# A change to a kernel

A Trainium2 kernel in Tile for eight cores. Each change is traced through the code before it is run; then its result is given, and at the end why.

## The reference

~~~python
import numpy as np
import jax
import jax.numpy as jnp
def _softmax(x, axis=-1):
    return jax.nn.softmax(x, axis=axis)
def _gelu(x):
    return jax.nn.gelu(x, approximate=True)
def _silu(x):
    return jax.nn.silu(x)
def _sigmoid(x):
    return jax.nn.sigmoid(x)
def _layernorm(x, axis=-1, eps=1e-05):
    m = jnp.mean(x, axis=axis, keepdims=True)
    v = jnp.var(x, axis=axis, keepdims=True)
    return (x - m) / jnp.sqrt(v + eps)
def _scatter_add(tgt, idx, src, axis=0):
    return tgt.at[idx].add(src)
def _segment_sum(src, seg, n):
    return jax.ops.segment_sum(src, seg, n)
kernel_name = 'mk_adaln_ffn_d1_seqx_r2_6b2e8a'
def setup_float32(seed: int=0):
    np.random.seed(seed)
    _w = jnp.asarray
    def _rec_inputs():
        import jax
        import jax.numpy as jnp
        _rk = jax.random.key(0)
        x = -0.000125 + 0.9999 * jax.random.normal(jax.random.fold_in(_rk, 1), (32, 128, 2048), jnp.float32)
        _lenS = 128 - jax.random.randint(jax.random.fold_in(_rk, 7), (32,), 0, max(1, 128 // 4) + 1, jnp.int32)
        _lenS2 = 128 - jax.random.randint(jax.random.fold_in(_rk, 8), (32,), 0, max(1, 128 // 4) + 1, jnp.int32)
        cond_128 = 0.0061147 + 1.02565 * jax.random.normal(jax.random.fold_in(_rk, 11), (32, 128), jnp.float32)
        return (x, cond_128)
    x, cond_128 = _rec_inputs()
    def _L0_cond_setup():
        import jax, jax.numpy as jnp
        import numpy as np
        K = 8
        T = 1.0
        D_EMBD = 128
        IN_C = 128
        OUT_C = 128
        BS = 32
        H = 2048
        HID = 128
        key = jax.random.key(0)
        ks = jax.random.split(key, 10)
        s = lambda fan_in: 1.0 / np.sqrt(fan_in)
        return {'x': jax.random.normal(ks[0], (BS, IN_C, H), dtype=jnp.float32), 'embedding': jax.random.normal(ks[1], (BS, D_EMBD), dtype=jnp.float32), 'W0': jax.random.normal(ks[2], (D_EMBD, HID), dtype=jnp.float32) * s(D_EMBD), 'b0': jnp.zeros((HID,), dtype=jnp.float32), 'W1': jax.random.normal(ks[3], (HID, HID), dtype=jnp.float32) * s(HID), 'b1': jnp.zeros((HID,), dtype=jnp.float32), 'W2': jax.random.normal(ks[4], (HID, K), dtype=jnp.float32) * s(HID), 'b2': jnp.zeros((K,), dtype=jnp.float32), 'weight': jax.random.normal(ks[5], (K, OUT_C, IN_C, 1), dtype=jnp.float32) * s(IN_C), 'bias_k': jax.random.normal(ks[6], (K, OUT_C), dtype=jnp.float32) * 0.1}
    _L0_cond_all = _L0_cond_setup()
    _L0_cond_in = {k: v for k, v in _L0_cond_all.items() if k in ('W0', 'b0', 'W1', 'b1', 'W2', 'b2', 'weight', 'bias_k')}
    del _L0_cond_all
    def _L0_ffn_setup():
        import jax, jax.numpy as jnp
        import numpy as np
        @jax.custom_vjp
        def ste_sign(w):
            return jnp.sign(w)
        def _ste_fwd(w):
            return (jnp.sign(w), w)
        def _ste_bwd(w, g):
            mask = ((w > -1) & (w < 1)).astype(g.dtype)
            return (g * mask,)
        ste_sign.defvjp(_ste_fwd, _ste_bwd)
        key = jax.random.key(0)
        k = jax.random.split(key, 6)
        B, S, H, O, E = (4, 1024, 2048, 2048, 8)
        return {'x': jax.random.normal(k[0], (B, S, H), dtype=jnp.float32), 'weight': jax.random.normal(k[1], (O, H), dtype=jnp.float32) * 0.02, 'bias': jax.random.normal(k[2], (O,), dtype=jnp.float32) * 0.02, 'gate_w': jax.random.normal(k[3], (E, H), dtype=jnp.float32) * 0.02, 'in_channel_scale': jax.random.normal(k[4], (E, H), dtype=jnp.float32), 'out_channel_scale': jax.random.normal(k[5], (E, O), dtype=jnp.float32)}
    _L0_ffn_all = _L0_ffn_setup()
    _L0_ffn_in = {k: v for k, v in _L0_ffn_all.items() if k in ('weight', 'bias', 'gate_w', 'in_channel_scale', 'out_channel_scale')}
    del _L0_ffn_all
    return {'x': x, 'cond_128': cond_128, 'L0_cond_W0': _L0_cond_in['W0'], 'L0_cond_b0': _L0_cond_in['b0'], 'L0_cond_W1': _L0_cond_in['W1'], 'L0_cond_b1': _L0_cond_in['b1'], 'L0_cond_W2': _L0_cond_in['W2'], 'L0_cond_b2': _L0_cond_in['b2'], 'L0_cond_weight': _L0_cond_in['weight'], 'L0_cond_bias_k': _L0_cond_in['bias_k'], 'L0_ffn_weight': _L0_ffn_in['weight'], 'L0_ffn_bias': _L0_ffn_in['bias'], 'L0_ffn_gate_w': _L0_ffn_in['gate_w'], 'L0_ffn_in_channel_scale': _L0_ffn_in['in_channel_scale'], 'L0_ffn_out_channel_scale': _L0_ffn_in['out_channel_scale']}
def reference_float32(x, cond_128, L0_cond_W0, L0_cond_b0, L0_cond_W1, L0_cond_b1, L0_cond_W2, L0_cond_b2, L0_cond_weight, L0_cond_bias_k, L0_ffn_weight, L0_ffn_bias, L0_ffn_gate_w, L0_ffn_in_channel_scale, L0_ffn_out_channel_scale):
    import jax
    import jax.numpy as jnp
    def _L0_cond_ref(x, embedding, W0, b0, W1, b1, W2, b2, weight, bias_k):
        import jax, jax.numpy as jnp
        import numpy as np
        K = 8
        T = 1.0
        D_EMBD = 128
        IN_C = 128
        OUT_C = 128
        BS = 32
        H = 2048
        HID = 128
        h = jax.nn.gelu(embedding @ W0 + b0, approximate=False)
        h = jax.nn.gelu(h @ W1 + b1, approximate=False)
        att = jax.nn.softmax((h @ W2 + b2) / T, axis=-1)
        agg_w = jnp.einsum('bk,koi->boi', att, weight[..., 0])
        agg_b = att @ bias_k
        out = jnp.einsum('boi,bih->boh', agg_w, x) + agg_b[:, :, None]
        return out
    def _L0_ffn_ref(x, weight, bias, gate_w, in_channel_scale, out_channel_scale):
        import jax, jax.numpy as jnp
        import numpy as np
        @jax.custom_vjp
        def ste_sign(w):
            return jnp.sign(w)
        def _ste_fwd(w):
            return (jnp.sign(w), w)
        def _ste_bwd(w, g):
            mask = ((w > -1) & (w < 1)).astype(g.dtype)
            return (g * mask,)
        ste_sign.defvjp(_ste_fwd, _ste_bwd)
        B, S, H = x.shape
        xf = x.reshape(-1, H)
        router_logits = xf @ gate_w.T
        routing = jax.nn.softmax(router_logits.astype(jnp.float32), axis=1).astype(x.dtype)
        in_scale = routing @ in_channel_scale
        out_scale = routing @ out_channel_scale
        wb = ste_sign(weight)
        out = xf * in_scale @ wb.T * out_scale + bias
        return out.reshape(B, S, -1)
    x = x + _L0_ffn_ref(_L0_cond_ref(x, cond_128, L0_cond_W0, L0_cond_b0, L0_cond_W1, L0_cond_b1, L0_cond_W2, L0_cond_b2, L0_cond_weight, L0_cond_bias_k), L0_ffn_weight, L0_ffn_bias, L0_ffn_gate_w, L0_ffn_in_channel_scale, L0_ffn_out_channel_scale)
    return x
_drawn_inputs = setup_float32
def setup_float32(seed=0):
    import zlib
    import numpy as np
    out = dict(_drawn_inputs(seed))
    spreads = {'L0_cond_b0': (0.0, 0.1), 'L0_cond_b1': (0.0, 0.1), 'L0_cond_b2': (0.0, 0.1)}
    factors = {'L0_ffn_bias': 6.988}
    for name, (base, spread) in spreads.items():
        noise = np.random.default_rng([zlib.crc32(name.encode()), seed]).standard_normal(out[name].shape)
        drawn = base * np.exp(spread * noise) if base else spread * noise
        out[name] = jnp.asarray(drawn.astype(out[name].dtype))
    for name, factor in factors.items():
        out[name] = (out[name] * factor).astype(out[name].dtype)
    return out
def setup_inputs():
    return {k: jnp.asarray(v).astype(jnp.bfloat16) for k, v in setup_float32(0).items()}
def reference(**inputs):
    out = reference_float32(**{k: v.astype(jnp.float32) for k, v in inputs.items()})
    return jax.tree.map(lambda v: v.astype(jnp.bfloat16), out)
~~~

## The kernel

This version passes the check below.

~~~python
import concourse.bass as bass
import concourse.tile as tile
from concourse import mybir
from concourse.masks import make_identity
from concourse.libnrt import PhysicalAddress
from concourse.kernels.custom_comms.operand import get_peer_info
from concourse.replica_groups import logical_to_physical_core_id
from contextlib import ExitStack
BF = mybir.dt.bfloat16
F32 = mybir.dt.float32
ACTF = mybir.ActivationFunctionType
ALU = mybir.AluOpType
AX = mybir.AxisListType
CORES = ("core_a", "core_b", "hbm")
def input_shard_spec():
    return {
        "x": (CORES, None, None),
        "cond_128": (CORES, None),
    }
def kernel(tc, ins, outs):
    nc = tc.nc
    out = outs[0].rearrange("b o h -> (b o) h")
    P = 128
    NB = 4
    H = 2048
    HC = H // P
    NJ = 4
    JW = 512
    SL = JW // 8
    E = 8
    NR = NJ * NB
    ND = 7
    G = 16
    x = ins["x"]
    W = ins["L0_ffn_weight"].rearrange("(j r q) h -> j r q h", j=NJ, r=8)
    PE, POOL = mybir.EngineType.PE, mybir.EngineType.Pool
    with ExitStack() as ctx:
        const = ctx.enter_context(tc.tile_pool(name="const", bufs=1))
        work = ctx.enter_context(tc.tile_pool(name="work", bufs=2))
        ps_z = ctx.enter_context(tc.tile_pool(name="ps_z", bufs=2, space=bass.MemoryType.PSUM))
        ps_s = ctx.enter_context(tc.tile_pool(name="ps_s", bufs=2, space=bass.MemoryType.PSUM))
        ps_m = ctx.enter_context(tc.tile_pool(name="ps_m", bufs=2, space=bass.MemoryType.PSUM))
        recv = const.tile([P, 7, NR - ND, JW], BF, name="recv")
        rx = nc.dram_tensor("rx_rounds", [7, ND, P, JW], BF)
        wt = const.tile([P, NJ, 8, HC * SL], BF, name="wt")
        wts = const.tile([P, NJ, HC, SL], BF, name="wts")
        cc = ctx.enter_context(tc.collective(replica_groups=[list(range(8))], sems=NJ + NR,
                                             shared_outs=[recv[:], rx[:], wt[:]]))
        sched = ExitStack()
        sched.enter_context(tc.manual_schedule(engines={PE, POOL}))
        def ctile(shape, dt, name):
            return const.tile(shape, dt, name=name)
        def column(v):
            return v.rearrange("(d o) -> d o", o=1)
        embT = ctile([P, NB], BF, "embT")
        W0 = ctile([P, P], BF, "W0")
        W1 = ctile([P, P], BF, "W1")
        W2 = ctile([P, E], BF, "W2")
        b01 = ctile([P, 2], BF, "b01")
        b01f = ctile([P, 2], F32, "b01f")
        warm = ctile([P, 2], F32, "warm")
        b2Pf = ctile([P, 1], F32, "b2Pf")
        b2 = ctile([P, E], BF, "b2")
        wkP = ctile([P, E, P], BF, "wkP")
        bkP = ctile([P, P], BF, "bkP")
        wn = ctile([P, H], BF, "wn")
        xs = [ctile([P, H], BF, f"x{b}") for b in range(NB)]
        fb = ctile([P, H], BF, "fb")
        sc = ctile([P, H], BF, "sc")
        ident = ctile([P, P], BF, "ident")
        ones = ctile([P, P], BF, "ones")
        nc.vector.memset(b01f[:], 0.0)
        nc.vector.memset(sc[:], 0.0)
        nc.vector.memset(bkP[:], 0.0)
        nc.vector.memset(ones[:], 1.0 / G)
        nc.sync.dma_start(out=embT[:], in_=ins["cond_128"].rearrange("b d -> d b"),
                          allow_slow_non_contiguous=True)
        nc.scalar.dma_start(out=W0[:], in_=ins["L0_cond_W0"][:, :])
        nc.sync.dma_start(out=b01[:, 0:1], in_=column(ins["L0_cond_b0"]), allow_slow_non_contiguous=True)
        nc.scalar.dma_start(out=W1[:], in_=ins["L0_cond_W1"][:, :])
        nc.scalar.activation(warm[:], b01f[:], ACTF.Gelu)
        nc.scalar.dma_start(out=b01[:, 1:2], in_=column(ins["L0_cond_b1"]), allow_slow_non_contiguous=True)
        nc.scalar.dma_start(out=W2[:], in_=ins["L0_cond_W2"][:, :])
        pid = nc.sync.partition_id()
        def load_w(j):
            k = j % 2
            nc.sync.dma_start(out=wn[k * SL:(k + 1) * SL, :],
                              in_=W[j, bass.ds(pid, 1), :, :].rearrange("r q h -> (r q) h"))
        load_w(0)
        nc.sync.dma_start(out=wkP[:], in_=ins["L0_cond_weight"].rearrange("k (g e) i u -> (k g) e (i u)", e=E))
        for hf in range(2):
            nc.sync.dma_start(out=xs[0][:, hf * 1024:(hf + 1) * 1024], in_=x[0, :, hf * 1024:(hf + 1) * 1024])
        load_w(1)
        make_identity(nc, ident[:])
        nc.gpsimd.dma_start(out=b2[:], in_=ins["L0_cond_b2"].rearrange("(o k) -> o k", o=1).broadcast_to([P, E]))
        nc.gpsimd.dma_start(out=bkP[:].rearrange("(k g) o -> k g o", g=G)[:, 0, :], in_=ins["L0_cond_bias_k"][:, :])
        nc.gpsimd.dma_start(out=sc[96:96 + E, :], in_=ins["L0_ffn_gate_w"][:, :])
        nc.gpsimd.dma_start(out=sc[0:E, :], in_=ins["L0_ffn_in_channel_scale"][:, :])
        nc.gpsimd.dma_start(out=sc[32:32 + E, :], in_=ins["L0_ffn_in_channel_scale"][:, :])
        nc.gpsimd.dma_start(out=sc[64:64 + E, :], in_=ins["L0_ffn_out_channel_scale"][:, :])
        rpad, rT, rTo = [], [], []
        for i in range(2):
            rpad.append(ctile([P, 4, 32], BF, f"rpad{i}"))
            nc.gpsimd.memset(rpad[i][:], 0.0)
        for b in range(NB):
            rT.append(ctile([P, P], BF, f"rT{b}"))
            rTo.append(ctile([P, P], BF, f"rTo{b}"))
            nc.gpsimd.memset(rTo[b][:], 0.0)
        nc.vector.tensor_copy(b01f[:], b01[:])
        W2r = ctile([P, E, G], BF, "W2r")
        nc.vector.tensor_copy(W2r[:], W2[:].unsqueeze(2).broadcast_to([P, E, G]))
        mask = ctile([P, G], BF, "mask")
        maskf = ctile([P, G], F32, "maskf")
        nc.vector.reduce_sum(maskf[:], ident[:].rearrange("p (k g) -> p g k", g=G), axis=AX.X)
        nc.vector.tensor_copy(mask[:], maskf[:])
        b2k = ctile([P, E], F32, "b2k")
        nc.vector.reduce_sum(b2k[:], ident[:].rearrange("p (k g) -> p k g", g=G), axis=AX.X)
        nc.vector.tensor_tensor(b2k[:], b2k[:], b2[:], ALU.mult)
        nc.vector.reduce_sum(b2Pf[:], b2k[:], axis=AX.X)
        def mtile(name):
            return ps_m.tile([P, 2, 512], F32, name=name, tag="m")
        def stile(name, shape, dt):
            return ps_s.tile(shape, dt, name=name, tag="s")
        h1p = mtile("h1p")
        nc.tensor.matmul(h1p[:, 0, 0:NB], W0[:], embT[:], start=True, stop=True)
        h1 = ctile([P, NB], BF, "h1")
        nc.scalar.activation(h1[:], h1p[:, 0, 0:NB], ACTF.Gelu, bias=b01f[:, 0:1])
        h2p = mtile("h2p")
        nc.tensor.matmul(h2p[:, 0, 0:NB], W1[:], h1[:], start=True, stop=True)
        h2 = ctile([P, NB], BF, "h2")
        nc.scalar.activation(h2[:], h2p[:, 0, 0:NB], ACTF.Gelu, bias=b01f[:, 1:2])
        attp = mtile("attp")
        for b in range(NB):
            nc.tensor.matmul(attp[:, 0, b * E:(b + 1) * E], h2[:, b:b + 1].broadcast_to([P, P]), W2[:],
                             start=True, stop=True)
        nc.tensor.matmul(attp[:, 1, 0:NB], W2r[:].rearrange("p k g -> p (k g)"), h2[:], start=True, stop=True)
        lg = ctile([P, NB, E], F32, "lg")
        nc.vector.tensor_tensor(lg[:], attp[:, 0, 0:NB * E].rearrange("p (b k) -> p b k", k=E),
                                b2[:].unsqueeze(1).broadcast_to([P, NB, E]), ALU.add)
        mx = ctile([P, NB], F32, "mx")
        nc.vector.reduce_max(mx[:], lg[:], axis=AX.X)
        lgT = ctile([P, NB], F32, "lgT")
        nc.vector.scalar_tensor_tensor(lgT[:], attp[:, 1, 0:NB], b2Pf[:, 0:1], mx[:], op0=ALU.add, op1=ALU.subtract)
        exT = ctile([P, NB], BF, "exT")
        nc.scalar.activation(exT[:], lgT[:], ACTF.Exp)
        sel = ctile([P, NB, G], BF, "sel")
        nc.vector.tensor_tensor(sel[:], mask[:].unsqueeze(1).broadcast_to([P, NB, G]),
                                exT[:].unsqueeze(2).broadcast_to([P, NB, G]), ALU.mult)
        def transpose_w(j):
            k = j % 2
            wp = stile("wp", [P, HC, SL], BF)
            for c in range(HC):
                nc.tensor.transpose(wp[:, c, :], wn[k * SL:(k + 1) * SL, c * P:(c + 1) * P],
                                    ident[k * SL:(k + 1) * SL, k * SL:(k + 1) * SL])
            nc.scalar.activation(wts[:, j], wp[:], ACTF.Sign)
        def gather_w(j):
            cc.remote_dma_broadcast_einops(wt[:, j], wts[:, j].rearrange("p c q -> p (c q)"),
                                           remote_sem=cc.sems[j], repeat="R p f -> S p R f")
            cc.wait_inc(cc.sems[j], 16, acquire=[wt[:, j]])
        transpose_w(0)
        gather_w(0)
        load_w(2)
        awp = stile("awp", [P, E, NB * G], F32)
        for e in range(E):
            nc.tensor.matmul(awp[:, e, :], wkP[:, e, :], sel[:].rearrange("p b g -> p (b g)"), start=True, stop=True)
        smp = mtile("smp")
        nc.tensor.matmul(smp[:, 0, 0:NB], ones[:], exT[:], start=True, stop=True)
        rs = ctile([P, NB], F32, "rs")
        nc.vector.reciprocal(rs[:], smp[:, 0, 0:NB])
        aws = []
        for b in range(NB):
            aw = ctile([P, P], BF, f"aw{b}")
            nc.vector.tensor_scalar(aw[:].rearrange("p (g e) -> p e g", e=E),
                                    awp[:].rearrange("p e (b g) -> p e b g", g=G)[:, :, b, :],
                                    rs[:, b:b + 1], None, op0=ALU.mult)
            aws.append(aw)
        att = ctile([P, NB], BF, "att")
        nc.vector.tensor_tensor(att[:], exT[:], rs[:], ALU.mult)
        abp = mtile("abp")
        for b in range(NB):
            nc.tensor.matmul(abp[:, 0, b * P:(b + 1) * P], att[:, b:b + 1].broadcast_to([P, P]), bkP[:],
                             start=True, stop=True)
        ab = ctile([P, NB, P], F32, "ab")
        nc.scalar.copy(ab[:].rearrange("p b t -> p (b t)"), abp[:, 0, :])
        def gate_t():
            gTp = stile("gTp", [P, HC * E], BF)
            for c in range(HC):
                nc.tensor.transpose(gTp[:, c * E:(c + 1) * E], sc[96:96 + E, c * P:(c + 1) * P],
                                    ident[96:96 + E, 96:96 + E])
            nc.vector.tensor_copy(gT[:].rearrange("p c e -> p (c e)"), gTp[:])
        gT = ctile([P, HC, E], BF, "gT")
        us = [ctile([P, HC, P], BF, f"yT{b}") for b in range(NB)]
        def y_part(b):
            yT = us[b]
            yps = [mtile("yp"), mtile("yp")]
            for q in (0, 2, 1, 3):
                yp = yps[q // 2][:, q % 2, :]
                biased = q >= 2
                if biased:
                    nc.tensor.matmul(yp, att[:, b:b + 1].broadcast_to([P, P]),
                                     bkP[:].unsqueeze(1).broadcast_to([P, 4, P]),
                                     start=True, stop=False, skip_group_check=True)
                for c4 in range(4):
                    c = q * 4 + c4
                    nc.tensor.matmul(yp[:, c4 * P:(c4 + 1) * P], xs[b][:, c * P:(c + 1) * P], aws[b][:],
                                     start=not biased, stop=True, skip_group_check=True)
                dst = yT[:, q * 4:(q + 1) * 4, :]
                src = yp.rearrange("p (c t) -> p c t", t=P)
                if biased:
                    nc.scalar.copy(dst, src)
                else:
                    nc.vector.tensor_tensor(dst, src, ab[:, b, :].unsqueeze(1).broadcast_to([P, 4, P]), ALU.add)
        def route_part(b):
            yT = us[b]
            lp = stile("lp", [P, E], F32)
            order = [q * 4 + c4 for q in (0, 2, 1, 3) for c4 in range(4)]
            for n, c in enumerate(order):
                nc.tensor.matmul(lp[:], yT[:, c, :], gT[:, c, :], start=(n == 0), stop=(n == HC - 1))
            nm = work.tile([P, 1], F32, name="nm")
            nc.vector.tensor_reduce(nm[:], lp[:], axis=AX.X, op=ALU.max, negate=True)
            re = work.tile([P, E], F32, name="re")
            rsum = work.tile([P, 1], F32, name="rsum")
            nc.scalar.activation(re[:], lp[:], ACTF.Exp, bias=nm[:, 0:1], accum_out=rsum[:, 0:1])
            rrec = work.tile([P, 1], F32, name="rrec")
            nc.vector.reciprocal(rrec[:], rsum[:])
            rp = rpad[b % 2]
            nc.vector.tensor_scalar(rp[:, :, 0:E], re[:].unsqueeze(1).broadcast_to([P, 4, E]), rrec[:, 0:1], None,
                                    op0=ALU.mult)
        def u_part(b):
            yT = us[b]
            rTp = stile("rTp", [P, P], BF)
            nc.tensor.transpose(rTp[:], rpad[b % 2][:].rearrange("p a b -> p (a b)"), ident[:])
            nc.vector.tensor_copy(rT[b][:], rTp[:])
            nc.vector.tensor_copy(rTo[b][64:64 + E, :], rTp[64:64 + E, :])
            for hf in range(2):
                sp = mtile("sp")
                for c4 in range(4):
                    for g in range(2):
                        c = hf * 8 + g * 4 + c4
                        nc.tensor.matmul(sp[:, g, c4 * P:(c4 + 1) * P],
                                         sc[32 * g:32 * g + E, c * P:(c + 1) * P], rT[b][32 * g:32 * g + E, :],
                                         start=True, stop=True)
                for g in range(2):
                    cs = slice(hf * 8 + g * 4, hf * 8 + g * 4 + 4)
                    nc.vector.tensor_tensor(yT[:, cs, :], yT[:, cs, :],
                                            sp[:, g, :].rearrange("p (c t) -> p c t", t=P), ALU.mult)
        zst = []
        def main(j, t):
            op = stile("op", [P, JW], F32)
            nc.tensor.matmul(op[:], rTo[t][:], sc[:, j * JW:(j + 1) * JW], start=True, stop=True)
            osb = work.tile([P, JW], BF, name="osb")
            nc.scalar.copy(osb[:], op[:])
            zo = xs[t][:, j * JW:(j + 1) * JW]
            nc.vector.tensor_tensor(zo, zo, fb[:, j * JW:(j + 1) * JW], ALU.add)
            zp = ps_z.tile([P, 512], F32, name="zp", tag="z")
            wv = wt[:, j].rearrange("p r (c q) -> p c r q", q=SL)
            for c in range(HC):
                nc.tensor.matmul(zp[:].rearrange("p (r q) -> p r q", q=SL), us[t][:, c, :], wv[:, c],
                                 start=(c == 0), stop=(c == HC - 1))
            zm = work.tile([P, JW], BF, name="zm")
            nc.vector.tensor_tensor(zm[:], zp[:], osb[:], ALU.mult)
            nc.vector.tensor_tensor(zo, zm[:], zo, ALU.add)
            zst.append((j, t, zo))
        y_part(0)
        gate_t()
        route_part(0)
        transpose_w(1)
        nc.gpsimd.dma_start(out=xs[1][:], in_=x[1])
        gather_w(1)
        load_w(3)
        u_part(0)
        nc.gpsimd.dma_start(out=fb[:], in_=ins["L0_ffn_bias"].rearrange("(o k) -> o k", o=1).broadcast_to([P, H]))
        for b in range(2, NB):
            nc.gpsimd.dma_start(out=xs[b][:], in_=x[b])
        transpose_w(2)
        gather_w(2)
        main(0, 0)
        y_part(1)
        transpose_w(3)
        gather_w(3)
        route_part(1)
        main(1, 0)
        u_part(1)
        main(0, 1)
        y_part(2)
        route_part(2)
        main(1, 1)
        u_part(2)
        main(0, 2)
        y_part(3)
        route_part(3)
        main(1, 2)
        u_part(3)
        main(0, 3)
        main(1, 3)
        for j in (2, 3):
            for t in range(NB):
                main(j, t)
        sched.close()
        for arm in tc.SwitchCoreId([mybir.EngineType.Pool, mybir.EngineType.SP], n=128):
            me = arm.logical % 8
            base = arm.logical - me
            at = lambda r: PhysicalAddress.from_phys(
                logical_to_physical_core_id(base + r, arm.node_id_4), node_id=arm.node_id_4)
            def slot(r, s):
                return rx[s, r] if r < ND else recv[:, s, r - ND, :]
            if me != 0:
                peer = get_peer_info(arm.pa, at(0))
                for r in range(NR):
                    cc.remote_dma(slot(r, me - 1), zst[r][2], remote_sem=cc.sems[NJ + r],
                                  pid=peer.peer_pid, routing_id=peer.peer_routing_id,
                                  dma_engine_mask=peer.peer_dma_mask)
            else:
                cc.wait_entry_barrier(synchronizes=[recv[:], rx[:]])
                tot = sum(get_peer_info(at(s), arm.pa).peer_dma_mask.bit_count() for s in range(1, 8))
                for r in range(NR):
                    j, t, zo = zst[r]
                    cols = slice(j * JW, (j + 1) * JW)
                    nc.sync.dma_start(out=out[t * P:(t + 1) * P, cols], in_=zo)
                    o4 = out.rearrange("(s t p) h -> s t p h", s=8, p=P)[1:8, t, :, cols]
                    if r < ND:
                        src = rx[:, r]
                        cc.wait_inc(cc.sems[NJ + r], tot, acquire=[src])
                        nc.sync.dma_start(out=o4, in_=src)
                    else:
                        src = recv[:, :, r - ND, :]
                        cc.wait_inc(cc.sems[NJ + r], tot, acquire=[src])
                        nc.sync.dma_start(out=o4.rearrange("s p h -> p s h"), in_=src)
~~~

## The check

Each version is built for the chip and then run in the instruction-level simulator with its race detector on. The run must end, and the outputs must be finite and agree with the reference within bounds. A version can fail by a data race, a semaphore race, a deadlock, NaN or inf, wrong values, a read of memory that it has not written, or a refusal by the build. The simulator fills memory that was never written with NaN and refuses most reads of bytes that still belong to an earlier tile. Tile gives a tile its slot at its first write; tiles of one tag take their slots in the order in which the code first writes them, while other ready work may be reordered; a deadlock over slots is found when the kernel is built.

## Change 1, to the kernel above

~~~diff
--- before.py
+++ after.py
@@ -31,23 +31,24 @@
     NR = NJ * NB
     ND = 7
     G = 16
+    HH = HC // 2
     x = ins["x"]
     W = ins["L0_ffn_weight"].rearrange("(j r q) h -> j r q h", j=NJ, r=8)
-    PE, POOL = mybir.EngineType.PE, mybir.EngineType.Pool
+    PE, POOL, ACT = mybir.EngineType.PE, mybir.EngineType.Pool, mybir.EngineType.Activation
     with ExitStack() as ctx:
         const = ctx.enter_context(tc.tile_pool(name="const", bufs=1))
         work = ctx.enter_context(tc.tile_pool(name="work", bufs=2))
         ps_z = ctx.enter_context(tc.tile_pool(name="ps_z", bufs=2, space=bass.MemoryType.PSUM))
         ps_s = ctx.enter_context(tc.tile_pool(name="ps_s", bufs=2, space=bass.MemoryType.PSUM))
-        ps_m = ctx.enter_context(tc.tile_pool(name="ps_m", bufs=2, space=bass.MemoryType.PSUM))
+        ps_m = ctx.enter_context(tc.tile_pool(name="ps_m", bufs=4, space=bass.MemoryType.PSUM))
         recv = const.tile([P, 7, NR - ND, JW], BF, name="recv")
         rx = nc.dram_tensor("rx_rounds", [7, ND, P, JW], BF)
-        wt = const.tile([P, NJ, 8, HC * SL], BF, name="wt")
+        wt = const.tile([P, NJ, 2, 8, HH * SL], BF, name="wt")
         wts = const.tile([P, NJ, HC, SL], BF, name="wts")
-        cc = ctx.enter_context(tc.collective(replica_groups=[list(range(8))], sems=NJ + NR,
+        cc = ctx.enter_context(tc.collective(replica_groups=[list(range(8))], sems=2 * NJ + NR,
                                              shared_outs=[recv[:], rx[:], wt[:]]))
         sched = ExitStack()
-        sched.enter_context(tc.manual_schedule(engines={PE, POOL}))
+        sched.enter_context(tc.manual_schedule(engines={PE, POOL, ACT}))
         def ctile(shape, dt, name):
             return const.tile(shape, dt, name=name)
         def column(v):
@@ -57,7 +58,9 @@
         W1 = ctile([P, P], BF, "W1")
         W2 = ctile([P, E], BF, "W2")
         b01 = ctile([P, 2], BF, "b01")
-        b01f = ctile([P, 2], F32, "b01f")
+        b0f = ctile([P, 1], F32, "b0f")
+        b1f = ctile([P, 1], F32, "b1f")
+        zero = ctile([P, 1], F32, "zero")
         warm = ctile([P, 2], F32, "warm")
         b2Pf = ctile([P, 1], F32, "b2Pf")
         b2 = ctile([P, E], BF, "b2")
@@ -69,7 +72,7 @@
         sc = ctile([P, H], BF, "sc")
         ident = ctile([P, P], BF, "ident")
         ones = ctile([P, P], BF, "ones")
-        nc.vector.memset(b01f[:], 0.0)
+        nc.vector.memset(zero[:], 0.0)
         nc.vector.memset(sc[:], 0.0)
         nc.vector.memset(bkP[:], 0.0)
         nc.vector.memset(ones[:], 1.0 / G)
@@ -78,20 +81,20 @@
         nc.scalar.dma_start(out=W0[:], in_=ins["L0_cond_W0"][:, :])
         nc.sync.dma_start(out=b01[:, 0:1], in_=column(ins["L0_cond_b0"]), allow_slow_non_contiguous=True)
         nc.scalar.dma_start(out=W1[:], in_=ins["L0_cond_W1"][:, :])
-        nc.scalar.activation(warm[:], b01f[:], ACTF.Gelu)
+        nc.scalar.activation(warm[:, 0:1], zero[:], ACTF.Gelu)
         nc.scalar.dma_start(out=b01[:, 1:2], in_=column(ins["L0_cond_b1"]), allow_slow_non_contiguous=True)
-        nc.scalar.dma_start(out=W2[:], in_=ins["L0_cond_W2"][:, :])
         pid = nc.sync.partition_id()
-        def load_w(j):
+        def load_w(j, eng, pid):
             k = j % 2
-            nc.sync.dma_start(out=wn[k * SL:(k + 1) * SL, :],
-                              in_=W[j, bass.ds(pid, 1), :, :].rearrange("r q h -> (r q) h"))
-        load_w(0)
+            eng.dma_start(out=wn[k * SL:(k + 1) * SL, :],
+                          in_=W[j, bass.ds(pid, 1), :, :].rearrange("r q h -> (r q) h"))
+        load_w(0, nc.sync, pid)
         nc.sync.dma_start(out=wkP[:], in_=ins["L0_cond_weight"].rearrange("k (g e) i u -> (k g) e (i u)", e=E))
         for hf in range(2):
             nc.sync.dma_start(out=xs[0][:, hf * 1024:(hf + 1) * 1024], in_=x[0, :, hf * 1024:(hf + 1) * 1024])
-        load_w(1)
+        nc.sync.dma_start(out=xs[1][:], in_=x[1])
         make_identity(nc, ident[:])
+        nc.gpsimd.dma_start(out=W2[:], in_=ins["L0_cond_W2"][:, :])
         nc.gpsimd.dma_start(out=b2[:], in_=ins["L0_cond_b2"].rearrange("(o k) -> o k", o=1).broadcast_to([P, E]))
         nc.gpsimd.dma_start(out=bkP[:].rearrange("(k g) o -> k g o", g=G)[:, 0, :], in_=ins["L0_cond_bias_k"][:, :])
         nc.gpsimd.dma_start(out=sc[96:96 + E, :], in_=ins["L0_ffn_gate_w"][:, :])
@@ -106,7 +109,9 @@
             rT.append(ctile([P, P], BF, f"rT{b}"))
             rTo.append(ctile([P, P], BF, f"rTo{b}"))
             nc.gpsimd.memset(rTo[b][:], 0.0)
-        nc.vector.tensor_copy(b01f[:], b01[:])
+        pid_p = nc.gpsimd.partition_id()
+        nc.vector.tensor_copy(b0f[:], b01[:, 0:1])
+        nc.vector.tensor_copy(b1f[:], b01[:, 1:2])
         W2r = ctile([P, E, G], BF, "W2r")
         nc.vector.tensor_copy(W2r[:], W2[:].unsqueeze(2).broadcast_to([P, E, G]))
         mask = ctile([P, G], BF, "mask")
@@ -118,29 +123,31 @@
         nc.vector.tensor_tensor(b2k[:], b2k[:], b2[:], ALU.mult)
         nc.vector.reduce_sum(b2Pf[:], b2k[:], axis=AX.X)
         def mtile(name):
-            return ps_m.tile([P, 2, 512], F32, name=name, tag="m")
+            return ps_m.tile([P, 512], F32, name=name, tag="m")
         def stile(name, shape, dt):
             return ps_s.tile(shape, dt, name=name, tag="s")
         h1p = mtile("h1p")
-        nc.tensor.matmul(h1p[:, 0, 0:NB], W0[:], embT[:], start=True, stop=True)
+        nc.tensor.matmul(h1p[:, 0:NB], W0[:], embT[:], start=True, stop=True)
         h1 = ctile([P, NB], BF, "h1")
-        nc.scalar.activation(h1[:], h1p[:, 0, 0:NB], ACTF.Gelu, bias=b01f[:, 0:1])
+        nc.scalar.activation(h1[:], h1p[:, 0:NB], ACTF.Gelu, bias=b0f[:, 0:1])
         h2p = mtile("h2p")
-        nc.tensor.matmul(h2p[:, 0, 0:NB], W1[:], h1[:], start=True, stop=True)
+        nc.tensor.matmul(h2p[:, 0:NB], W1[:], h1[:], start=True, stop=True)
         h2 = ctile([P, NB], BF, "h2")
-        nc.scalar.activation(h2[:], h2p[:, 0, 0:NB], ACTF.Gelu, bias=b01f[:, 1:2])
+        nc.scalar.activation(h2[:], h2p[:, 0:NB], ACTF.Gelu, bias=b1f[:, 0:1])
+        nc.scalar.activation(warm[:, 1:2], zero[:], ACTF.Exp)
         attp = mtile("attp")
+        lgTp = mtile("lgTp")
         for b in range(NB):
-            nc.tensor.matmul(attp[:, 0, b * E:(b + 1) * E], h2[:, b:b + 1].broadcast_to([P, P]), W2[:],
+            nc.tensor.matmul(attp[:, b * E:(b + 1) * E], h2[:, b:b + 1].broadcast_to([P, P]), W2[:],
                              start=True, stop=True)
-        nc.tensor.matmul(attp[:, 1, 0:NB], W2r[:].rearrange("p k g -> p (k g)"), h2[:], start=True, stop=True)
+        nc.tensor.matmul(lgTp[:, 0:NB], W2r[:].rearrange("p k g -> p (k g)"), h2[:], start=True, stop=True)
         lg = ctile([P, NB, E], F32, "lg")
-        nc.vector.tensor_tensor(lg[:], attp[:, 0, 0:NB * E].rearrange("p (b k) -> p b k", k=E),
+        nc.vector.tensor_tensor(lg[:], attp[:, 0:NB * E].rearrange("p (b k) -> p b k", k=E),
                                 b2[:].unsqueeze(1).broadcast_to([P, NB, E]), ALU.add)
         mx = ctile([P, NB], F32, "mx")
         nc.vector.reduce_max(mx[:], lg[:], axis=AX.X)
         lgT = ctile([P, NB], F32, "lgT")
-        nc.vector.scalar_tensor_tensor(lgT[:], attp[:, 1, 0:NB], b2Pf[:, 0:1], mx[:], op0=ALU.add, op1=ALU.subtract)
+        nc.vector.scalar_tensor_tensor(lgT[:], lgTp[:, 0:NB], b2Pf[:, 0:1], mx[:], op0=ALU.add, op1=ALU.subtract)
         exT = ctile([P, NB], BF, "exT")
         nc.scalar.activation(exT[:], lgT[:], ACTF.Exp)
         sel = ctile([P, NB, G], BF, "sel")
@@ -152,36 +159,42 @@
             for c in range(HC):
                 nc.tensor.transpose(wp[:, c, :], wn[k * SL:(k + 1) * SL, c * P:(c + 1) * P],
                                     ident[k * SL:(k + 1) * SL, k * SL:(k + 1) * SL])
-            nc.scalar.activation(wts[:, j], wp[:], ACTF.Sign)
-        def gather_w(j):
-            cc.remote_dma_broadcast_einops(wt[:, j], wts[:, j].rearrange("p c q -> p (c q)"),
-                                           remote_sem=cc.sems[j], repeat="R p f -> S p R f")
-            cc.wait_inc(cc.sems[j], 16, acquire=[wt[:, j]])
+            for hh in range(2):
+                cs = slice(hh * HH, (hh + 1) * HH)
+                nc.scalar.activation(wts[:, j, cs, :], wp[:, cs, :], ACTF.Sign)
+        def gather_w(j, hh):
+            sem = cc.sems[2 * j + hh]
+            cc.remote_dma_broadcast_einops(wt[:, j, hh], wts[:, j, hh * HH:(hh + 1) * HH, :].rearrange("p c q -> p (c q)"),
+                                           remote_sem=sem, repeat="R p f -> S p R f")
+            cc.wait_inc(sem, 16, acquire=[wt[:, j, hh]])
         transpose_w(0)
-        gather_w(0)
-        load_w(2)
+        gather_w(0, 0)
+        load_w(1, nc.gpsimd, pid_p)
+        gather_w(0, 1)
+        nc.gpsimd.dma_start(out=xs[2][:], in_=x[2])
+        nc.gpsimd.dma_start(out=fb[:], in_=ins["L0_ffn_bias"].rearrange("(o k) -> o k", o=1).broadcast_to([P, H]))
+        smp = mtile("smp")
+        nc.tensor.matmul(smp[:, 0:NB], ones[:], exT[:], start=True, stop=True)
+        rs = ctile([P, NB], F32, "rs")
+        nc.vector.reciprocal(rs[:], smp[:, 0:NB])
         awp = stile("awp", [P, E, NB * G], F32)
         for e in range(E):
             nc.tensor.matmul(awp[:, e, :], wkP[:, e, :], sel[:].rearrange("p b g -> p (b g)"), start=True, stop=True)
-        smp = mtile("smp")
-        nc.tensor.matmul(smp[:, 0, 0:NB], ones[:], exT[:], start=True, stop=True)
-        rs = ctile([P, NB], F32, "rs")
-        nc.vector.reciprocal(rs[:], smp[:, 0, 0:NB])
-        aws = []
-        for b in range(NB):
-            aw = ctile([P, P], BF, f"aw{b}")
-            nc.vector.tensor_scalar(aw[:].rearrange("p (g e) -> p e g", e=E),
+        aws = [ctile([P, P], BF, f"aw{b}") for b in range(NB)]
+        def agg_evac(b):
+            nc.vector.tensor_scalar(aws[b][:].rearrange("p (g e) -> p e g", e=E),
                                     awp[:].rearrange("p e (b g) -> p e b g", g=G)[:, :, b, :],
                                     rs[:, b:b + 1], None, op0=ALU.mult)
-            aws.append(aw)
+        agg_evac(0)
         att = ctile([P, NB], BF, "att")
         nc.vector.tensor_tensor(att[:], exT[:], rs[:], ALU.mult)
-        abp = mtile("abp")
+        for b in range(1, NB):
+            agg_evac(b)
+        abp = stile("abp", [P, NB, P], F32)
         for b in range(NB):
-            nc.tensor.matmul(abp[:, 0, b * P:(b + 1) * P], att[:, b:b + 1].broadcast_to([P, P]), bkP[:],
-                             start=True, stop=True)
+            nc.tensor.matmul(abp[:, b, :], att[:, b:b + 1].broadcast_to([P, P]), bkP[:], start=True, stop=True)
         ab = ctile([P, NB, P], F32, "ab")
-        nc.scalar.copy(ab[:].rearrange("p b t -> p (b t)"), abp[:, 0, :])
+        nc.scalar.copy(ab[:], abp[:])
         def gate_t():
             gTp = stile("gTp", [P, HC * E], BF)
             for c in range(HC):
@@ -192,12 +205,11 @@
         us = [ctile([P, HC, P], BF, f"yT{b}") for b in range(NB)]
         def y_part(b):
             yT = us[b]
-            yps = [mtile("yp"), mtile("yp")]
             for q in (0, 2, 1, 3):
-                yp = yps[q // 2][:, q % 2, :]
+                yp = mtile("yp")
                 biased = q >= 2
                 if biased:
-                    nc.tensor.matmul(yp, att[:, b:b + 1].broadcast_to([P, P]),
+                    nc.tensor.matmul(yp[:], att[:, b:b + 1].broadcast_to([P, P]),
                                      bkP[:].unsqueeze(1).broadcast_to([P, 4, P]),
                                      start=True, stop=False, skip_group_check=True)
                 for c4 in range(4):
@@ -205,7 +217,7 @@
                     nc.tensor.matmul(yp[:, c4 * P:(c4 + 1) * P], xs[b][:, c * P:(c + 1) * P], aws[b][:],
                                      start=not biased, stop=True, skip_group_check=True)
                 dst = yT[:, q * 4:(q + 1) * 4, :]
-                src = yp.rearrange("p (c t) -> p c t", t=P)
+                src = yp[:].rearrange("p (c t) -> p c t", t=P)
                 if biased:
                     nc.scalar.copy(dst, src)
                 else:
@@ -233,17 +245,17 @@
             nc.vector.tensor_copy(rT[b][:], rTp[:])
             nc.vector.tensor_copy(rTo[b][64:64 + E, :], rTp[64:64 + E, :])
             for hf in range(2):
-                sp = mtile("sp")
+                sp = [mtile("sp"), mtile("sp")]
                 for c4 in range(4):
                     for g in range(2):
                         c = hf * 8 + g * 4 + c4
-                        nc.tensor.matmul(sp[:, g, c4 * P:(c4 + 1) * P],
+                        nc.tensor.matmul(sp[g][:, c4 * P:(c4 + 1) * P],
                                          sc[32 * g:32 * g + E, c * P:(c + 1) * P], rT[b][32 * g:32 * g + E, :],
                                          start=True, stop=True)
                 for g in range(2):
                     cs = slice(hf * 8 + g * 4, hf * 8 + g * 4 + 4)
                     nc.vector.tensor_tensor(yT[:, cs, :], yT[:, cs, :],
-                                            sp[:, g, :].rearrange("p (c t) -> p c t", t=P), ALU.mult)
+                                            sp[g][:].rearrange("p (c t) -> p c t", t=P), ALU.mult)
         zst = []
         def main(j, t):
             op = stile("op", [P, JW], F32)
@@ -253,44 +265,45 @@
             zo = xs[t][:, j * JW:(j + 1) * JW]
             nc.vector.tensor_tensor(zo, zo, fb[:, j * JW:(j + 1) * JW], ALU.add)
             zp = ps_z.tile([P, 512], F32, name="zp", tag="z")
-            wv = wt[:, j].rearrange("p r (c q) -> p c r q", q=SL)
+            wv = wt[:, j].rearrange("p h r (c q) -> p h c r q", q=SL)
             for c in range(HC):
-                nc.tensor.matmul(zp[:].rearrange("p (r q) -> p r q", q=SL), us[t][:, c, :], wv[:, c],
+                nc.tensor.matmul(zp[:].rearrange("p (r q) -> p r q", q=SL), us[t][:, c, :], wv[:, c // HH, c % HH],
                                  start=(c == 0), stop=(c == HC - 1))
             zm = work.tile([P, JW], BF, name="zm")
             nc.vector.tensor_tensor(zm[:], zp[:], osb[:], ALU.mult)
             nc.vector.tensor_tensor(zo, zm[:], zo, ALU.add)
             zst.append((j, t, zo))
+        gate_t()
         y_part(0)
-        gate_t()
         route_part(0)
+        y_part(1)
+        u_part(0)
+        route_part(1)
         transpose_w(1)
-        nc.gpsimd.dma_start(out=xs[1][:], in_=x[1])
-        gather_w(1)
-        load_w(3)
-        u_part(0)
-        nc.gpsimd.dma_start(out=fb[:], in_=ins["L0_ffn_bias"].rearrange("(o k) -> o k", o=1).broadcast_to([P, H]))
-        for b in range(2, NB):
-            nc.gpsimd.dma_start(out=xs[b][:], in_=x[b])
+        main(0, 0)
+        gather_w(1, 0)
+        load_w(2, nc.gpsimd, pid_p)
+        gather_w(1, 1)
+        nc.gpsimd.dma_start(out=xs[3][:], in_=x[3])
+        load_w(3, nc.gpsimd, pid_p)
+        u_part(1)
+        y_part(2)
+        main(0, 1)
+        route_part(2)
+        u_part(2)
         transpose_w(2)
-        gather_w(2)
-        main(0, 0)
-        y_part(1)
-        transpose_w(3)
-        gather_w(3)
-        route_part(1)
-        main(1, 0)
-        u_part(1)
-        main(0, 1)
-        y_part(2)
-        route_part(2)
-        main(1, 1)
-        u_part(2)
+        gather_w(2, 0)
+        gather_w(2, 1)
         main(0, 2)
         y_part(3)
+        transpose_w(3)
+        gather_w(3, 0)
+        gather_w(3, 1)
+        main(1, 0)
         route_part(3)
+        u_part(3)
+        main(1, 1)
         main(1, 2)
-        u_part(3)
         main(0, 3)
         main(1, 3)
         for j in (2, 3):
@@ -307,7 +320,7 @@
             if me != 0:
                 peer = get_peer_info(arm.pa, at(0))
                 for r in range(NR):
-                    cc.remote_dma(slot(r, me - 1), zst[r][2], remote_sem=cc.sems[NJ + r],
+                    cc.remote_dma(slot(r, me - 1), zst[r][2], remote_sem=cc.sems[2 * NJ + r],
                                   pid=peer.peer_pid, routing_id=peer.peer_routing_id,
                                   dma_engine_mask=peer.peer_dma_mask)
             else:
@@ -320,9 +333,9 @@
                     o4 = out.rearrange("(s t p) h -> s t p h", s=8, p=P)[1:8, t, :, cols]
                     if r < ND:
                         src = rx[:, r]
-                        cc.wait_inc(cc.sems[NJ + r], tot, acquire=[src])
+                        cc.wait_inc(cc.sems[2 * NJ + r], tot, acquire=[src])
                         nc.sync.dma_start(out=o4, in_=src)
                     else:
                         src = recv[:, :, r - ND, :]
-                        cc.wait_inc(cc.sems[NJ + r], tot, acquire=[src])
+                        cc.wait_inc(cc.sems[2 * NJ + r], tot, acquire=[src])
                         nc.sync.dma_start(out=o4.rearrange("s p h -> p s h"), in_=src)
~~~

### Trace

1. Hunks in order.
- Setup: adds `HH = 8`. `ps_m` goes to 4 bufs, `wt` becomes `[P, 4, 2, 8, 512]`, sems go 20 to 24, and ACT joins `manual_schedule`.
- Biases: `b01f` splits into `b0f`, `b1f`, `zero`. Two `warm` activations use `zero`.
- Loads: `W2` moves to the Pool queue. `load_w` takes an engine and a pid. `load_w(1..3)` go to Pool, `xs[1]` to SP.
- `mtile` becomes one bank `[P, 512]`. `lgTp` and the two `sp` are new tiles, and `abp` moves to tag "s".
- Gather is split in halves with sems `2*j + hh`. `smp` precedes `awp`.
- `y_part`, `u_part` and `main` are re-indexed. The tail order changes and the result sems become `2*NJ + r`.

2. PSUM space. `ps_z` 2 banks, `ps_s` 2, `ps_m` 4 × `[P, 512]` F32 at 2048 B: 8 banks. Under tag "s", `wp` is 16·64·2 = 2048 B, `awp` 8·64·4 = 2048 B and `abp` 4·128·4 = 2048 B, one bank each. It fits exactly.

3. SBUF. `wt` holds 4·2·8·512·2 = 65536 B, the same as 4·8·1024·2. The growth is three `[P,1]` tiles minus one `[P,2]`. The large tiles (`recv` 64512, `wt` 65536, `wts` 8192, `wn` 4096, `xs` 16384, `fb` and `sc` 8192, `us` 16384, `wkP` 2048) give 185344 B. The rest adds roughly 12 KB, which stays below 208 KiB.

4. Are the small new tiles written before being read? `nc.vector.memset(zero[:], 0.0)` precedes both warm activations. `b0f` and `b1f` come from `tensor_copy` of `b01[:, 0:1]` and `b01[:, 1:2]`, each loaded by its own DMA earlier in the code. The `h1` and `h2` activations read `b0f[:, 0:1]` and `b1f[:, 0:1]`, which exist. `warm` is never read. `W2` is loaded on Pool before `W2r` and the `attp` matmuls in code order.

5. Is the half layout consistent? Sender: `wts[:, j, hh*8:(hh+1)*8, :]` flattens to 512 elements, c-major. It lands per source rank in `wt[:, j, hh]`, `[P, 8, 512]`, matching `"R p f -> S p R f"`. Reader: `"p h r (c q) -> p h c r q"`, indexed `c // HH, c % HH`. For c=0 that is half 0 slot 0; c=7 gives (0,7); c=8 gives (1,0); c=15 gives (1,7). Each is `[P, 8, 64]`, matching the `zp` view. The weight column index r·64+q is unchanged.

6. Can a semaphore be met by the wrong increment? Gather sems are 0..7 (`2*3+1 = 7`), results `2*NJ + r` = 8..23, and 24 are declared. Both the send and the two waits use `2*NJ + r`. Each half owns its sem, so the other half cannot fill its count of 16. Does 16 still hold for half a payload? The previous transfer moved `[128, 1024]`, this one `[128, 512]`, with the same partition count and the same eight destinations. The code that maps a broadcast to increments is not printed. The Trainium skill's DMA page makes the engine count follow the slowest dimension, here 128 in both cases. Nothing printed makes 16 depend on the row length.

7. `wn` halves. k=0 receives j=0 (SP) and j=2 (Pool); k=1 receives j=1 and j=3 (Pool). The early `load_w(1)` on SP is replaced by `load_w(1, nc.gpsimd, pid_p)` after `gather_w(0, 0)`, ahead of `transpose_w(1)`. `load_w(2)` follows `transpose_w(0)`; `load_w(3)` follows `transpose_w(1)`; `transpose_w(2)` and `(3)` come later still. Tile sees every access as a tile access, so the write-after-read waits are generated. `pid_p` is produced on Pool and used only on Pool, before its first use.

8. Pool order. `gather_w(0,0)` needs Sign of half 0. If `wait_inc` sits on Pool, it needs all eight cores to send gather 0. That send depends on `ident`, `wn` rows 0-63 and ACT's earlier instructions, none of which needs anything Pool issues later. Then come `load_w(1)`, gather (0,1), `xs[2]`, `fb`, gather (1,0). The last needs `transpose_w(1)`, whose load was already issued. `load_w(2)`, (1,1), `xs[3]` and `load_w(3)` precede their readers. Gathers 2 and 3 need transposes 2 and 3, whose loads stand before them. No instruction waits on a later Pool instruction.

9. ACT in code order against PE. ACT: W0, W1, warm, b01, h1, h2, warm Exp, exT, Sign0 twice, ab, y0 copies (q2, q3), Exp0, y1 copies, Exp1, Sign1, osb(0,0). PE: h1p, h2p, attp, lgTp, wp0, smp, awp, abp, gTp, y0, lp0, y1, rTp0 and sp, lp1, wp1, main(0,0). Could `rTp0` wait on something ACT does late? It needs `rpad[0]`, hence Exp0, which stands before the y1 copies and needs only lp0. The y1 copies need y1 on PE, earlier than rTp0. The two orders agree.

10. Slots of "s": wp0 in 0, awp in 1. abp waits for Sign0, gTp for `agg_evac` (0..3), lp0 for `ab`, rTp0 for the gTp copy, lp1 for the lp0 readers (nm, Exp0), and wp1 for the rTp0 copies. Each release depends on earlier PE work plus ACT or DVE. Middle trip: op(0,1) after the y2 block, lp2 next, rTp2, wp2, op(0,2). ACT has osb(0,1), Exp2, Sign2, osb(0,2), the same order. Last: op(3,2) and op(3,3) alternate, freed by osb copies.

11. Slots of "m": h1p, h2p, attp, lgTp fill four; smp takes h1p's after Gelu. y0 takes four single banks freed by `lg`, `lgT`, `rs` and Gelu. `sp` is first written g=0 then g=1, the order of the two `mtile` calls, so no slot inversion. Four live `sp` fit, and the older ones wait on DVE only.

12. PSUM flags and row tiles. In `y_part` the biased bank begins with a 512-wide `start=True`, then four `start=False` of 128 columns with nothing between. Unbiased pieces never accumulate. In `u_part`, g=0 uses rows 0-7 and g=1 rows 32-39, that is, different row tiles. The Trainium skill (PSUM) says different row tiles may not write one bank together; `sp[0]` and `sp[1]` are separate banks, so this stays apart. `lgT` takes one PSUM input, `lgTp`, and `mx` is in SBUF: legal.

13. Order of phases. `y_part(t)` reads `xs[t]` before any `main(·, t)` overwrites it: y1 before (0,1), y2 before (0,2), y3 before (0,3). `u_part(3)` precedes (0,3). `rpad[0]` is read in `u_part(0)` before `route_part(2)` writes it; `rpad[1]` in `u_part(1)` before `route_part(3)`. `fb` is loaded before main(0,0). `gate_t` comes after `gT` and `us` are made. main(1,0) follows both halves of gather 1.

14. Work slots: osb two deep. osb(0,2) waits for zm(0,0), which needs PE main(0,0), waiting on `wt[:, 0]` only; every core sends gather 0 before that. Cross-core, main(1,0) waits for gather 1, sent from work preceding it. No ring between cores forms.

15. Result list. Mains before the loop: (0,0),(0,1),(0,2),(1,0),(1,1),(1,2),(0,3),(1,3), eight; plus eight gives NR = 16. Receiver and senders index the same `zst`, so the order change carries through `j, t, zo = zst[r]`.

16. Weighing. No fault was found. The riskiest new access is the half gather into `wt[:, j, hh]` read by `wv[:, c // HH, c % HH]`; it is closed by `cc.wait_inc(sem, 16, acquire=[wt[:, j, hh]])` with its own sem. The second risk, a stuck order on ACT, closes in steps 9 and 10. The unprinted broadcast helper leaves some doubt. The forecast is a pass.

Verdict before the run: it passes the check (chance of passing: 80 in 100).

### Result

The version passed the check.

## Why change 1 passed

A near version gave wrong values:

~~~text
AssertionError: relative error 6.016734e-01 > 2e-2
assert 0.6016734092631068 < 0.02
~~~

From that version to this one:

~~~diff
--- before.py
+++ after.py
@@ -209,12 +209,12 @@
                 yp = mtile("yp")
                 biased = q >= 2
+                if biased:
+                    nc.tensor.matmul(yp[:], att[:, b:b + 1].broadcast_to([P, P]),
+                                     bkP[:].unsqueeze(1).broadcast_to([P, 4, P]),
+                                     start=True, stop=False, skip_group_check=True)
                 for c4 in range(4):
                     c = q * 4 + c4
                     nc.tensor.matmul(yp[:, c4 * P:(c4 + 1) * P], xs[b][:, c * P:(c + 1) * P], aws[b][:],
-                                     start=True, stop=not biased, skip_group_check=True)
-                if biased:
-                    nc.tensor.matmul(yp[:], att[:, b:b + 1].broadcast_to([P, P]),
-                                     bkP[:].unsqueeze(1).broadcast_to([P, 4, P]),
-                                     start=False, stop=True, skip_group_check=True)
+                                     start=not biased, stop=True, skip_group_check=True)
                 dst = yT[:, q * 4:(q + 1) * 4, :]
                 src = yp[:].rearrange("p (c t) -> p c t", t=P)
~~~

The easiest place to break is the biased banks of `y_part`, q=2 and q=3, where five matmuls share one `yp` bank. The rule comes from the Trainium skill (the PSUM page): a matmul with the first flag clears the written-bits of the whole 2 KiB bank in the quadrants it writes, not the data. A matmul without it adds where a bit is set and overwrites where it is clear.

In this version the 512-wide bias matmul comes first with `start=True`, so all 512 columns have their bits set. The four 128-column products run with `start=not biased`, which is False, and add to the bias.

The near version ran the four products first, each with `start=True`. Each cleared its predecessors' bits, leaving only columns 384 to 511 set. The closing 512-wide bias matmul with `start=False` then added there and overwrote columns 0 to 383 with bias alone. Six of the eight chunks in q=2 and q=3 lost their product. The message gives only "relative error 6.016734e-01 > 2e-2" and names no tile, but these lines are the only difference, so the link is all but certain.

The unbiased banks may use `start=True` four times because clearing bits keeps data and nothing there accumulates later. The kernel before the change also had the bias first.

On a chip. No chip run of this version is shown, and a pass in the simulator leaves that open.

The trace in hindsight. Step 12 decided it: it read the bias matmul as first and the four products as `start=False`, but did not state that a starting matmul clears the whole bank's bits, which rules out four starting products ahead of the bias matmul.

Step 9, "needs only lp0": Exp0 also takes `bias=nm[:, 0:1]`, written by VectorE. Step 11, "the older ones wait on DVE only": the four `sp` of `u_part(0)` take the slots of `y_part(1)`'s `yp`, two of which `nc.scalar.copy(dst, src)` frees. Step 14, "waiting on `wt[:, 0]` only", holds for data from other cores alone: `main(0, 0)` also waits for `us[0]`, which `u_part(0)` multiplies on VectorE. All three orders still hold.

Step 6 rested on the unprinted helper: eight senders add 2 each, 16 in all, whatever the row length. Step 8's "if" is settled: by default `cc.wait_inc` holds no engine; users of the acquired buffer wait. The pass settles both here.

To carry over. When several matmuls share one PSUM bank and quadrant, replay the written-bits in issue order: a start on any sub-range clears the bits of the whole bank, so a full-width accumulation placed after several starting pieces adds only to the last piece.
